# Edge ranking within receiving blocks shared between the vector and GpSimd engines, with a two-buffer running count

A Trainium2 kernel in raw Bass, reviewed for correctness before it was run.

## The reference

~~~python
import numpy as np
import jax
import jax.numpy as jnp
def _softmax(x, axis=-1):
    return jax.nn.softmax(x, axis=axis)
def _gelu(x):
    return jax.nn.gelu(x, approximate=True)
def _silu(x):
    return jax.nn.silu(x)
def _sigmoid(x):
    return jax.nn.sigmoid(x)
def _layernorm(x, axis=-1, eps=1e-05):
    m = jnp.mean(x, axis=axis, keepdims=True)
    v = jnp.var(x, axis=axis, keepdims=True)
    return (x - m) / jnp.sqrt(v + eps)
def _scatter_add(tgt, idx, src, axis=0):
    return tgt.at[idx].add(src)
def _segment_sum(src, seg, n):
    return jax.ops.segment_sum(src, seg, n)
kernel_name = 'mk_gps_d1_gnn_r8_44b1e4'
def setup_inputs(seed: int=0):
    np.random.seed(seed)
    _w = jnp.asarray
    def _rec_inputs():
        import jax
        import jax.numpy as jnp
        _gk = jax.random.key(seed)
        x = -0.0006008 + 1.001 * jax.random.normal(jax.random.fold_in(_gk, 1), (1250, 512), jnp.float32)
        src = jax.random.randint(jax.random.fold_in(_gk, 2), (40000,), 0, 1250, jnp.int32)
        dst = jax.random.randint(jax.random.fold_in(_gk, 3), (40000,), 0, 1250, jnp.int32)
        _o = jnp.argsort(dst, stable=True)
        src = src[_o]
        dst = dst[_o]
        edge_attr_20 = jax.random.uniform(jax.random.fold_in(_gk, 12), (40000, 20), jnp.float32, 0.0, 0.999999)
        edge_attr_3 = -0.0005747 + 0.998114 * jax.random.normal(jax.random.fold_in(_gk, 13), (40000, 3), jnp.float32)
        edge_weight = jax.random.uniform(jax.random.fold_in(_gk, 14), (40000,), jnp.float32, 0.0, 0.999973)
        return (x, src, dst, edge_attr_20, edge_attr_3, edge_weight)
    x, src, dst, edge_attr_20, edge_attr_3, edge_weight = _rec_inputs()
    def _L0_gnn_setup():
        import jax, jax.numpy as jnp
        import numpy as np
        N_ATOMS = 625
        N_EDGES = 6250
        C = 128
        F = 128
        N_RBF = 20
        LOG2 = float(np.log(2.0))
        Y0 = float(1.0 / np.sqrt(4.0 * np.pi))
        Y1_SCALE = float(np.sqrt(3.0 / (4.0 * np.pi)))
        def shifted_softplus(x):
            return jax.nn.softplus(x) - LOG2
        def _forward(x, idx_i, idx_j, f_ij, rcut_ij, r_ij, W_in2f_s, W_in2f_v, Wf1, bf1, Wf2, bf2, W1_s, W1_v, W2_s, W2_v):
            n = x.shape[0]
            e = r_ij.shape[0]
            xs = x[:, :C] @ (W_in2f_s / np.sqrt(C))
            xv = jnp.einsum('nci,cf->nfi', x[:, C:].reshape(n, C, 3), W_in2f_v) / np.sqrt(C)
            sj = xs[idx_j]
            vj = xv[idx_j]
            u = r_ij / jnp.linalg.norm(r_ij, axis=-1, keepdims=True)
            Yv = Y1_SCALE * u
            o0a = sj * Y0
            o0b = jnp.einsum('efi,ei->ef', vj, Yv) / np.sqrt(3.0)
            s2 = jnp.stack([o0a, o0b], axis=-1).reshape(e, 2 * F)
            ova = sj[:, :, None] * Yv[:, None, :]
            ovb = vj * Y0
            v2 = jnp.stack([ova, ovb], axis=2)
            w1 = jnp.cross(vj, Yv[:, None, :]) / np.sqrt(2.0)
            ax, ay, az = (vj[..., 0], vj[..., 1], vj[..., 2])
            bx, by, bz = (Yv[:, None, 0], Yv[:, None, 1], Yv[:, None, 2])
            t = jnp.stack([(ax * by + ay * bx) / np.sqrt(2.0), (ay * bz + az * by) / np.sqrt(2.0), (2.0 * az * bz - ax * bx - ay * by) / np.sqrt(6.0), (az * bx + ax * bz) / np.sqrt(2.0), (ax * bx - ay * by) / np.sqrt(2.0)], axis=-1)
            h = shifted_softplus(f_ij @ Wf1 + bf1)
            W = (h @ Wf2 + bf2) * rcut_ij[:, None]
            m_s = s2 * W[:, :2 * F]
            m_v = (v2.reshape(e, 2 * F, 3) * W[:, 2 * F:4 * F, None]).reshape(e, 6 * F)
            m_w = (w1 * W[:, 4 * F:5 * F, None]).reshape(e, 3 * F)
            m_t = (t * W[:, 5 * F:6 * F, None]).reshape(e, 5 * F)
            x_ij = jnp.concatenate([m_s, m_v, m_w, m_t], axis=1)
            agg = jax.ops.segment_sum(x_ij, idx_i, num_segments=n)
            S = agg[:, :2 * F] @ (W1_s / np.sqrt(2 * F))
            V = jnp.einsum('nmi,mc->nci', agg[:, 2 * F:8 * F].reshape(n, 2 * F, 3), W1_v) / np.sqrt(2 * F)
            S = shifted_softplus(S)
            S = S @ (W2_s / np.sqrt(C))
            V = jnp.einsum('nci,cd->ndi', V, W2_v) / np.sqrt(C)
            return jnp.concatenate([S, V.reshape(n, 3 * C)], axis=1)
        key = jax.random.key(seed)
        ks = jax.random.split(key, 16)
        f32 = jnp.float32
        x = jax.random.normal(ks[0], (N_ATOMS, 4 * C), f32)
        idx_i = jnp.sort(jax.random.randint(ks[1], (N_EDGES,), 0, N_ATOMS))
        idx_j = jax.random.randint(ks[2], (N_EDGES,), 0, N_ATOMS)
        f_ij = jax.random.uniform(ks[3], (N_EDGES, N_RBF), f32)
        rcut_ij = jax.random.uniform(ks[4], (N_EDGES,), f32)
        r_ij = jax.random.normal(ks[5], (N_EDGES, 3), f32)
        W_in2f_s = jax.random.normal(ks[6], (C, F), f32)
        W_in2f_v = jax.random.normal(ks[7], (C, F), f32)
        Wf1 = jax.random.normal(ks[8], (N_RBF, F), f32) / np.sqrt(N_RBF)
        bf1 = 0.1 * jax.random.normal(ks[9], (F,), f32)
        Wf2 = jax.random.normal(ks[10], (F, 6 * F), f32) / np.sqrt(F)
        bf2 = 0.1 * jax.random.normal(ks[11], (6 * F,), f32)
        W1_s = jax.random.normal(ks[12], (2 * F, C), f32)
        W1_v = jax.random.normal(ks[13], (2 * F, C), f32)
        W2_s = jax.random.normal(ks[14], (C, C), f32)
        W2_v = jax.random.normal(ks[15], (C, C), f32)
        return dict(x=x, idx_i=idx_i, idx_j=idx_j, f_ij=f_ij, rcut_ij=rcut_ij, r_ij=r_ij, W_in2f_s=W_in2f_s, W_in2f_v=W_in2f_v, Wf1=Wf1, bf1=bf1, Wf2=Wf2, bf2=bf2, W1_s=W1_s, W1_v=W1_v, W2_s=W2_s, W2_v=W2_v)
    _L0_gnn_all = _L0_gnn_setup()
    _L0_gnn_in = {k: v for k, v in _L0_gnn_all.items() if k in ('W_in2f_s', 'W_in2f_v', 'Wf1', 'bf1', 'Wf2', 'bf2', 'W1_s', 'W1_v', 'W2_s', 'W2_v')}
    del _L0_gnn_all
    def _L0_mix_setup():
        import jax, jax.numpy as jnp
        import numpy as np
        HEADS = 8
        DIM_HEAD = 64
        key = jax.random.key(seed)
        ks = jax.random.split(key, 6)
        dim = 512
        inner = HEADS * DIM_HEAD
        x = jax.random.normal(ks[0], (4, 512, dim), dtype=jnp.float32)
        s = 1.0 / np.sqrt(dim)
        Wq = jax.random.normal(ks[1], (dim, inner), dtype=jnp.float32) * s
        Wk = jax.random.normal(ks[2], (dim, inner), dtype=jnp.float32) * s
        Wv = jax.random.normal(ks[3], (dim, inner), dtype=jnp.float32) * s
        Wo = jax.random.normal(ks[4], (inner, dim), dtype=jnp.float32) * (1.0 / np.sqrt(inner))
        bo = jax.random.normal(ks[5], (dim,), dtype=jnp.float32) * 0.01
        return {'x': x, 'Wq': Wq, 'Wk': Wk, 'Wv': Wv, 'Wo': Wo, 'bo': bo}
    _L0_mix_all = _L0_mix_setup()
    _L0_mix_in = {k: v for k, v in _L0_mix_all.items() if k in ('Wq', 'Wk', 'Wv', 'Wo', 'bo')}
    del _L0_mix_all
    def _L0_ffn_setup():
        import jax, jax.numpy as jnp
        import numpy as np
        B, C, IN_LEN, OUT_LEN, E, TOP_K, N_I = (1, 1024, 512, 512, 8, 2, 16)
        key = jax.random.key(seed)
        ks = jax.random.split(key, 8)
        w = lambda k, shape, sc=0.02: jax.random.normal(k, shape, dtype=jnp.float32) * sc
        return {'x': jax.random.normal(ks[0], (B, C, IN_LEN), dtype=jnp.float32), 'Ins_tk': jax.random.normal(ks[1], (B, N_I, OUT_LEN), dtype=jnp.float32), 'gate_w': w(ks[2], (IN_LEN, E)), 'expert_w': w(ks[3], (E, IN_LEN, OUT_LEN)), 'expert_b': jnp.zeros((E, OUT_LEN), dtype=jnp.float32), 'gamma_w': w(ks[4], (E, OUT_LEN)), 'beta_w': w(ks[5], (E, OUT_LEN, OUT_LEN)), 'rmod_w': w(ks[6], (OUT_LEN, E))}
    _L0_ffn_all = _L0_ffn_setup()
    _L0_ffn_in = {k: v for k, v in _L0_ffn_all.items() if k in ('Ins_tk', 'gate_w', 'expert_w', 'expert_b', 'gamma_w', 'beta_w', 'rmod_w')}
    del _L0_ffn_all
    return {'x': x, 'src': src, 'dst': dst, 'edge_attr_20': edge_attr_20, 'edge_attr_3': edge_attr_3, 'edge_weight': edge_weight, 'L0_gnn_W_in2f_s': _L0_gnn_in['W_in2f_s'], 'L0_gnn_W_in2f_v': _L0_gnn_in['W_in2f_v'], 'L0_gnn_Wf1': _L0_gnn_in['Wf1'], 'L0_gnn_bf1': _L0_gnn_in['bf1'], 'L0_gnn_Wf2': _L0_gnn_in['Wf2'], 'L0_gnn_bf2': _L0_gnn_in['bf2'], 'L0_gnn_W1_s': _L0_gnn_in['W1_s'], 'L0_gnn_W1_v': _L0_gnn_in['W1_v'], 'L0_gnn_W2_s': _L0_gnn_in['W2_s'], 'L0_gnn_W2_v': _L0_gnn_in['W2_v'], 'L0_mix_Wq': _L0_mix_in['Wq'], 'L0_mix_Wk': _L0_mix_in['Wk'], 'L0_mix_Wv': _L0_mix_in['Wv'], 'L0_mix_Wo': _L0_mix_in['Wo'], 'L0_mix_bo': _L0_mix_in['bo'], 'L0_ffn_Ins_tk': _L0_ffn_in['Ins_tk'], 'L0_ffn_gate_w': _L0_ffn_in['gate_w'], 'L0_ffn_expert_w': _L0_ffn_in['expert_w'], 'L0_ffn_expert_b': _L0_ffn_in['expert_b'], 'L0_ffn_gamma_w': _L0_ffn_in['gamma_w'], 'L0_ffn_beta_w': _L0_ffn_in['beta_w'], 'L0_ffn_rmod_w': _L0_ffn_in['rmod_w']}
def reference(x, src, dst, edge_attr_20, edge_attr_3, edge_weight, L0_gnn_W_in2f_s, L0_gnn_W_in2f_v, L0_gnn_Wf1, L0_gnn_bf1, L0_gnn_Wf2, L0_gnn_bf2, L0_gnn_W1_s, L0_gnn_W1_v, L0_gnn_W2_s, L0_gnn_W2_v, L0_mix_Wq, L0_mix_Wk, L0_mix_Wv, L0_mix_Wo, L0_mix_bo, L0_ffn_Ins_tk, L0_ffn_gate_w, L0_ffn_expert_w, L0_ffn_expert_b, L0_ffn_gamma_w, L0_ffn_beta_w, L0_ffn_rmod_w):
    import jax
    import jax.numpy as jnp
    def _L0_gnn_ref(x, idx_i, idx_j, f_ij, rcut_ij, r_ij, W_in2f_s, W_in2f_v, Wf1, bf1, Wf2, bf2, W1_s, W1_v, W2_s, W2_v):
        import jax, jax.numpy as jnp
        import numpy as np
        N_ATOMS = 625
        N_EDGES = 6250
        C = 128
        F = 128
        N_RBF = 20
        LOG2 = float(np.log(2.0))
        Y0 = float(1.0 / np.sqrt(4.0 * np.pi))
        Y1_SCALE = float(np.sqrt(3.0 / (4.0 * np.pi)))
        def shifted_softplus(x):
            return jax.nn.softplus(x) - LOG2
        def _forward(x, idx_i, idx_j, f_ij, rcut_ij, r_ij, W_in2f_s, W_in2f_v, Wf1, bf1, Wf2, bf2, W1_s, W1_v, W2_s, W2_v):
            n = x.shape[0]
            e = r_ij.shape[0]
            xs = x[:, :C] @ (W_in2f_s / np.sqrt(C))
            xv = jnp.einsum('nci,cf->nfi', x[:, C:].reshape(n, C, 3), W_in2f_v) / np.sqrt(C)
            sj = xs[idx_j]
            vj = xv[idx_j]
            u = r_ij / jnp.linalg.norm(r_ij, axis=-1, keepdims=True)
            Yv = Y1_SCALE * u
            o0a = sj * Y0
            o0b = jnp.einsum('efi,ei->ef', vj, Yv) / np.sqrt(3.0)
            s2 = jnp.stack([o0a, o0b], axis=-1).reshape(e, 2 * F)
            ova = sj[:, :, None] * Yv[:, None, :]
            ovb = vj * Y0
            v2 = jnp.stack([ova, ovb], axis=2)
            w1 = jnp.cross(vj, Yv[:, None, :]) / np.sqrt(2.0)
            ax, ay, az = (vj[..., 0], vj[..., 1], vj[..., 2])
            bx, by, bz = (Yv[:, None, 0], Yv[:, None, 1], Yv[:, None, 2])
            t = jnp.stack([(ax * by + ay * bx) / np.sqrt(2.0), (ay * bz + az * by) / np.sqrt(2.0), (2.0 * az * bz - ax * bx - ay * by) / np.sqrt(6.0), (az * bx + ax * bz) / np.sqrt(2.0), (ax * bx - ay * by) / np.sqrt(2.0)], axis=-1)
            h = shifted_softplus(f_ij @ Wf1 + bf1)
            W = (h @ Wf2 + bf2) * rcut_ij[:, None]
            m_s = s2 * W[:, :2 * F]
            m_v = (v2.reshape(e, 2 * F, 3) * W[:, 2 * F:4 * F, None]).reshape(e, 6 * F)
            m_w = (w1 * W[:, 4 * F:5 * F, None]).reshape(e, 3 * F)
            m_t = (t * W[:, 5 * F:6 * F, None]).reshape(e, 5 * F)
            x_ij = jnp.concatenate([m_s, m_v, m_w, m_t], axis=1)
            agg = jax.ops.segment_sum(x_ij, idx_i, num_segments=n)
            S = agg[:, :2 * F] @ (W1_s / np.sqrt(2 * F))
            V = jnp.einsum('nmi,mc->nci', agg[:, 2 * F:8 * F].reshape(n, 2 * F, 3), W1_v) / np.sqrt(2 * F)
            S = shifted_softplus(S)
            S = S @ (W2_s / np.sqrt(C))
            V = jnp.einsum('nci,cd->ndi', V, W2_v) / np.sqrt(C)
            return jnp.concatenate([S, V.reshape(n, 3 * C)], axis=1)
        return _forward(x, idx_i, idx_j, f_ij, rcut_ij, r_ij, W_in2f_s, W_in2f_v, Wf1, bf1, Wf2, bf2, W1_s, W1_v, W2_s, W2_v)
    def _L0_mix_ref(x, Wq, Wk, Wv, Wo, bo):
        import jax, jax.numpy as jnp
        import numpy as np
        HEADS = 8
        DIM_HEAD = 64
        b, n, _ = x.shape
        h, d = (HEADS, DIM_HEAD)
        q = (x @ Wq).reshape(b, n, h, d).transpose(0, 2, 1, 3)
        k = (x @ Wk).reshape(b, n, h, d).transpose(0, 2, 1, 3)
        v = (x @ Wv).reshape(b, n, h, d).transpose(0, 2, 1, 3)
        q = jax.nn.softmax(q, axis=-1)
        k = jax.nn.softmax(k, axis=-1)
        context = jnp.einsum('bhnd,bhne->bhde', k, v)
        out = jnp.einsum('bhnd,bhde->bhne', q, context)
        out = out.transpose(0, 2, 1, 3).reshape(b, n, h * d)
        return out @ Wo + bo
    def _L0_ffn_ref(x, Ins_tk, gate_w, expert_w, expert_b, gamma_w, beta_w, rmod_w):
        import jax, jax.numpy as jnp
        import numpy as np
        B, C, IN_LEN, OUT_LEN, E, TOP_K, N_I = (1, 1024, 512, 512, 8, 2, 16)
        Bx, Cx, L = x.shape
        xf = x.reshape(-1, L)
        ins = Ins_tk[0]
        router_gamma = jnp.mean(ins @ rmod_w, axis=0)
        logits = xf @ gate_w + router_gamma
        probs = jax.nn.softmax(logits.astype(jnp.float32), axis=-1)
        rw, sel = jax.lax.top_k(probs, TOP_K)
        combine = jnp.sum(jax.nn.one_hot(sel, E, dtype=rw.dtype) * rw[..., None], axis=1)
        gam = jnp.mean(ins @ gamma_w.T, axis=0)
        bet = jnp.einsum('nh,ehd->ed', ins, beta_w) / N_I
        eo = jnp.einsum('nl,eld->end', xf, expert_w) + expert_b[:, None, :]
        mod = gam[:, None, None] * eo + bet[:, None, :]
        out = jnp.einsum('ne,end->nd', combine, mod)
        return out.reshape(Bx, Cx, OUT_LEN)
    xn = _layernorm(x, axis=-1)
    x = x + _L0_gnn_ref(xn, src, dst, edge_attr_20, edge_weight, edge_attr_3, L0_gnn_W_in2f_s, L0_gnn_W_in2f_v, L0_gnn_Wf1, L0_gnn_bf1, L0_gnn_Wf2, L0_gnn_bf2, L0_gnn_W1_s, L0_gnn_W1_v, L0_gnn_W2_s, L0_gnn_W2_v) + _L0_mix_ref(xn[None], L0_mix_Wq, L0_mix_Wk, L0_mix_Wv, L0_mix_Wo, L0_mix_bo)[0]
    x = x + _L0_ffn_ref(_layernorm(x, axis=-1)[None], L0_ffn_Ins_tk, L0_ffn_gate_w, L0_ffn_expert_w, L0_ffn_expert_b, L0_ffn_gamma_w, L0_ffn_beta_w, L0_ffn_rmod_w)[0]
    return x
_drawn_inputs = setup_inputs
def setup_inputs(seed=0):
    import zlib
    import numpy as np
    out = dict(_drawn_inputs(seed))
    spreads = {'L0_ffn_expert_b': (0.0, 0.8)}
    factors = {'L0_mix_bo': 6.336,
     'L0_ffn_expert_w': 3.934,
     'L0_ffn_gamma_w': 5.064,
     'L0_ffn_rmod_w': 4.401}
    for name, (base, spread) in spreads.items():
        noise = np.random.default_rng([zlib.crc32(name.encode()), seed]).standard_normal(out[name].shape)
        drawn = base * np.exp(spread * noise) if base else spread * noise
        out[name] = jnp.asarray(drawn.astype(out[name].dtype))
    for name, factor in factors.items():
        out[name] = (out[name] * factor).astype(out[name].dtype)
    return out
~~~

## The kernel before

This version passed the check below.

Parts that the change does not touch are left out, as marked.

~~~python
from contextlib import ExitStack
import numpy as np
import concourse.bass as bass
from concourse import mybir
F32 = mybir.dt.float32
F32R = mybir.dt.float32r
BF16 = mybir.dt.bfloat16
I32 = mybir.dt.int32
ALU = mybir.AluOpType
ACT = mybir.ActivationFunctionType
AX_X = mybir.AxisListType.X
ds = bass.ds
P = 128
GROUP = 512
TPQ = GROUP // P
QPI = 4
STEP = 4
RING = 4
EPS = 1e-5
def upto(i, per, j):
    return i * per + (j + 1)
def whole(i, s, n):
# ... lines 23 to 25 left out
def gps_layer(nc, x, src, dst, edge_attr_20, edge_attr_3, edge_weight, W_in2f_s, W_in2f_v, Wf1, bf1, Wf2, bf2,
              W1_s, W1_v, W2_s, W2_v, Wq, Wk, Wv, Wo, bo, Ins_tk, gate_w, expert_w, expert_b, gamma_w, beta_w,
              rmod_w, out):
    N, D = x.shape
    E, R = edge_attr_20.shape
    C = W_in2f_s.shape[0]
    KD = D // P
    NB = 10
    NT = N // NB
    HEADS, DH = 8, 64
    X8, OUT = expert_w.shape[0], expert_w.shape[2]
    NI = Ins_tk.shape[1]
    HALF = GROUP // 2
    PAIRS = NB
    QUADS = -(-((E + NB * (HALF - 1)) // HALF - PAIRS) // 2)
    GROUPS = QUADS + PAIRS
    NCOL = QUADS * TPQ + PAIRS * TPQ // 2
    FULL = E // P
    REM = E - FULL * P
    RC1 = FULL + 1
    SPARE = NCOL - FULL
    REC = 4 * C + 8
    COLS = RING * STEP
    STEPS = -(-RC1 // STEP)
    LOOPED = STEPS * STEP
    MSG = 8 * C
    Y0 = float(1.0 / np.sqrt(4.0 * np.pi))
    assert NB * NT == N and NT <= P and C == P and RC1 <= LOOPED <= NCOL and REM % 32 == 0 and OUT == D
    rec_dram = nc.dram_tensor("edge_records", [NCOL * P, REC], F32, kind="Internal").ap()
    SLOTS = (2 * N + X8 * (P - 1)) // P
    REGION = NB * P
    xs_dram = nc.dram_tensor("expert_inputs", [X8 * REGION + 2 * NB * (P - NT), D], F32, kind="Internal").ap()
    ys_dram = nc.dram_tensor("expert_outputs", [SLOTS * P, D], F32, kind="Internal").ap()
    tab_dram = nc.dram_tensor("node_table", [N, 4 * C], F32, kind="Internal").ap()
    ctx = ExitStack()
    with ctx:
        def sb(name, shape, dt=F32):
            return ctx.enter_context(nc.sbuf_tensor(name, shape, dt))
        def sem(name):
            return ctx.enter_context(nc.semaphore(name))
        def sems(name, n):
            return [sem(f"{name}{k}") for k in range(n)]
        PS = ctx.enter_context(nc.psum_tensor("PS", [P, 8, 512], F32))
        X = sb("X", [P, NB, D])
        ident = sb("ident", [P, P])
        iota_f = sb("iota_f", [P, P])
        ones = sb("ones", [P, 320])
        ltri = sb("ltri", [P, P])
        w1s = sb("w1s", [P, 2, C])
# ... lines 75 to 87 left out
        smq, smk = small[:, 144:152], small[:, 152:160]
        cnt = small[:, 160:170]
        tot = small[:, 170:180]
        pref = small[:, 180:190]
# ... lines 92 to 110 left out
        RR = sb("RR", [P, r2_words + r1_words])
# ... lines 112 to 118 left out
        XTQ = r2(NB * KD * NT).rearrange("p (t k n) -> p t k n", t=NB, k=KD)
        meta = r2(LOOPED * 8).rearrange("p (c m) -> p c m", m=8)
        posi = r2(NCOL).bitcast(I32)
        CHUNK = 8
        CHUNKS = -(-STEPS // CHUNK)
# ... lines 124 to 131 left out
        b2_rows = r2(4 * C)
        b2_at = at[0]
        r2(4 * C)
        WQ = r2(KD * D).rearrange("p (k n) -> p k n", k=KD)
        MO = WQ
        r1_base = r2_base + 4 * r2_words
        def rounded(name, word, shape, base=r1_base):
            return nc.alloc_sbuf_tensor_at(name, shape, F32R, offset=base + 4 * word)
        fT = rounded("fT", fT_at, [P, 2, 512], r2_base)
        Fst = rounded("feature_columns", fst_at, [P, 2, STEP, P], r2_base)
        def feature_halves(m):
            return Fst[:, m % 2, :, :].rearrange("p c (g w) -> p c g w", g=2)
        def twice(columns):
            return columns.unsqueeze(2).to_broadcast([P, STEP, 2, R])
        class Carve:
            def __init__(self, start=0):
                self.at = start
            def __call__(self, words):
                a = self.at
                self.at += words
                assert self.at <= r1_words, self.at
                return R1[:, a:a + words]
        acc_at = r1_words - NB * MSG
        c1 = Carve(2 * D)
        WV = c1(KD * D).rearrange("p (k n) -> p k n", k=KD)
        XNS = 4
        XN = c1(XNS * D).rearrange("p (s n) -> p s n", s=XNS)
        TAB = c1(2 * D).rearrange("p (s n) -> p s n", s=2)
        wsv = c1(2 * C).rearrange("p (w n) -> p w n", w=2)
        rraw = c1(RC1 * 3).rearrange("p (c i) -> p c i", i=3)
        rtmp = c1(RC1 * 3).rearrange("p (c i) -> p c i", i=3)
        ssq, inv = c1(RC1), c1(RC1)
        dsti = c1(RC1).bitcast(I32)
        two_rows = c1(P)
        c1_early = c1.at
        c1 = Carve(2 * D + COLS * REC + COLS + 4 * 512 + 2 * P)
        empty = c1(REC)
        blank = empty[:, 0:D]
        sorted_at = c1.at
        rcut = c1(RC1)
        srci = c1(RC1).bitcast(I32)
        srcf, bkt, rnk, tA, tB = [c1(RC1) for _ in range(5)]
        listed_at = c1.at
        tC, tD = [c1(RC1) for _ in range(2)]
        kd, pd = c1(SPARE), c1(SPARE)
        passed = c1(SPARE * 2 * NB).rearrange("p (c b) -> p c b", b=2 * NB)
        WK = c1(KD * D).rearrange("p (k n) -> p k n", k=KD)
        wo = WK
        assert c1.at <= acc_at
        c1.at = acc_at
        vn_at = c1.at
        VN = c1(NB * D).rearrange("p (t n) -> p t n", t=NB)
        kn_at = c1.at
        KN = c1(2 * D).rearrange("p (s n) -> p s n", s=2)
        QW = c1(D)
        ctxT = c1(KD * P).rearrange("p (k n) -> p k n", k=KD)
        bo_b = c1(D)
        ZW, ZPAD = 96, 104
        one_row = c1(ZPAD)
        assert X8 - 1 + ZW <= ZPAD
        mi_at = c1.at
        mi_bc = c1(KD * P).rearrange("p (k n) -> p k n", k=KD)
        ins_sb = c1(D)[0:NI, :]
        rows2 = c1(2 * D).rearrange("p (s n) -> p s n", s=2)
        gam_row, be_row = rows2[0:X8, 0, :], rows2[0:X8, 1, :]
        gamT = c1(KD * X8).rearrange("p (k e) -> p k e", k=KD)
        rmod = c1(KD * X8).rearrange("p (k e) -> p k e", k=KD)
        BSL = 2
        bslot = [R1[:, vn_at + n * KD * D:vn_at + (n + 1) * KD * D].rearrange("p (k n) -> p k n", k=KD)
                 for n in range(BSL)]
        assert BSL * KD <= NB
        bsum_at = [sorted_at, sorted_at + D, sorted_at + 2 * D, listed_at, listed_at + D, mi_at, mi_at + D, mi_at + 2 * D]
        assert sorted_at + 3 * D <= sorted_at + 5 * RC1 and listed_at + 2 * D <= listed_at + 2 * RC1 + 2 * SPARE * (NB + 1)
        bsum = [R1[:, w:w + D] for w in bsum_at]
        acc = R1[:, acc_at:r1_words]
        wf2_high = rounded("wf2_high", 0, [P, 4, C])
        wf2_low = rounded("wf2_low", D, [P, 4, C])
        c2 = Carve(2 * D)
        ST = c2(COLS * REC).rearrange("p (s r) -> p s r", r=REC)
        idxst = c2(COLS).bitcast(I32)
        hidden_at = c2.at
        h_high = rounded("h_high", c2.at, [P, 2, 512])
        h_low = rounded("h_low", c2.at + 1024, [P, 2, 512])
        c2(2048)
        wf1_parts = rounded("wf1_parts", c2.at, [P, P])
        c2(P)
        assert c1_early <= c2.at - P <= acc_at
        in_hidden = 4 * 512 // RC1
        mask_at = [hidden_at + b * RC1 if b < in_hidden else kn_at + (b - in_hidden) * RC1 for b in range(NB)]
        assert c1_early <= hidden_at and (NB - in_hidden) * RC1 <= 3 * D
        block_mask = [R1[:, w:w + RC1] for w in mask_at]
        RBS, GBS, MBS, OHS, PSS = 6, 5, 2, 3, 4
        GROWS, MROWS = 5, 7
# ... lines 225 to 229 left out
        GB = below(GBS * TPQ * GROWS * C).rearrange("p (s t k n) -> p s t k n", s=GBS, t=TPQ, k=GROWS)
        RB = below(RBS * TPQ * REC).rearrange("p (s t r) -> p s t r", s=RBS, t=TPQ)
        OH = below(OHS * TPQ * P).rearrange("p (s t n) -> p s t n", s=OHS, t=TPQ)
        MB = below(MBS * TPQ * MROWS * C).rearrange("p (s t k n) -> p s t k n", s=MBS, t=TPQ, k=MROWS)
# ... lines 234 to 237 left out
        MIX = [(t + 7) % NB for t in range(NB)]
        LATE_RECORDS = 4
# ... lines 240 to 249 left out
        XGS, YBS = 4, 4
        c4 = Late()
        AT = c4(2 * 8 * P).rearrange("p (s k n) -> p s k n", s=2, k=8)
# ... lines 253 to 261 left out
        XF = c4(NB * D).rearrange("p (t n) -> p t n", t=NB)
        XG = RR[:, XF_at:XF_at + XGS * D].rearrange("p (s n) -> p s n", s=XGS)
        YB = RR[:, XF_at + XGS * D:XF_at + (XGS + YBS) * D].rearrange("p (s n) -> p s n", s=YBS)
# ... lines 265 to 282 left out
        MORE = SLOTS - X8
# ... lines 284 to 292 left out
        WR = nc.alloc_sbuf_tensor_at("expert_w_raw", [P, X8 * KD * OUT], F32, offset=r2_base + 4 * WL_at)
        we_high = rounded("expert_w_high", WH_at, [P, X8 * KD * OUT], r2_base)
        we_low = rounded("expert_w_low", WL_at, [P, X8 * KD * OUT], r2_base)
        YG = RR[:, WH_at:WH_at + 2 * NB * D].rearrange("p (t k n) -> p t k n", t=NB, k=2)
        wf1 = sb("wf1", [P, P])
        wf2 = sb("wf2", [P, 4, C])
        wf2raw = tz[:, 0, :]
        b2raw = tz[0:2, 1, :]
        b2f, b2scr = hT[0:2, 0, :], hT[0:2, 1, :]
        b2hi = rounded("b2_high", fT_at, [2, 512], r2_base)
        b2hl = rounded("b2_parts", b2_at, [P, 4 * C], r2_base)
        ones2 = sb("ones_in_two_rows", [P, P], F32R)
        ident_r = sb("ident_rounded", [P, P], F32R)
        def beta_slot(e):
            return 0 if e == 0 else (e + 1) % BSL
        def beta_round(e):
            return len([b for b in range(e) if beta_slot(b) == beta_slot(e)])
        def landed(c):
            return 16 * STEP * len(range(c, STEPS, RING))
        def tiles_in(q):
            return TPQ if q < QUADS else TPQ // 2
        def tiles(q):
            return sum(tiles_in(u) for u in range(q))
        def gathers(q):
            return 16 * sum(tiles_in(u) for u in range(q % GBS, q + 1, GBS))
        def all_gathers(k):
            return 16 * sum(tiles_in(u) for u in range(k, GROUPS, GBS))
        consts = sem("constants_ready")
        pool_step = sem("pool_step")
        dve_step = sem("dve_step")
        x_in = sems("x_in", 2)
        wsv_in, wqkv_in, wo_in = sem("wsv_in"), sems("wqkv_in", 3), sem("wo_in")
        bo_in, ffn_small_in, w12_in = sem("bo_in"), sem("ffn_small_in"), sem("w12_in")
        edge_in, f_in, rcut_in, wf_in, b2_in = sem("edge_in"), sems("f_in", 2), sem("rcut_in"), sem("wf_in"), sem("b2_in")
        edge_zero = sem("edge_buffers_filled")
        regions_blank = sem("expert_regions_blank")
        w_ordered, w_rounded = sem("filter_weights_ordered"), sem("filter_weights_rounded")
        nrm_inv, dirs_ready = sem("inverse_norms_ready"), sem("directions_ready")
        var_ready, std_ready, nrm_sq, nrm_root = sem("var_ready"), sem("std_ready"), sem("norm_sq"), sem("norm_root")
        xn_ready = sem("xn_ready")
        xT_psum, xT_ready = sem("xT_psum"), sem("xT_ready")
        tab_psum, tab_ready, tab_out = sem("table_psum"), sem("table_ready"), sems("table_out", 2)
        q_psum, k_psum, v_psum = sem("q_psum"), sem("k_psum"), sem("v_psum")
        q_shift, k_shift, q_exp, k_exp = sem("q_shifted"), sem("k_shifted"), sem("q_exp"), sem("k_exp")
        q_norm, k_norm, v_ready = sem("q_normal"), sem("k_normal"), sem("v_ready")
        qT_psum, qT_ready = sem("qT_psum"), sem("qT_ready")
        counts_ready, counts_psum = sem("counts_ready"), sem("counts_psum")
        counts_read, places_ready = sem("counts_read"), sem("spare_places_ready")
        spare_bases = sem("spare_bases_ready")
        moments, squares = sem("row_means"), sem("row_squares")
        empty_ready, empty_scattered = sem("empty_record_ready"), sem("empty_scattered")
        ctx_psum, ctx_ready = sem("context_psum"), sem("context_added")
        mo_psum, mo_ready = sem("context_wo_psum"), sem("context_wo_ready")
        y_psum, mix_added = sem("mix_psum"), sem("mix_added")
        mi_psum, z_ready = sem("ins_mean_psum"), sem("ins_mean_spread")
        gamT_ready = sem("gammaT_ready")
        gam_psum, gam_read = sem("gamma_psum"), sem("gamma_read")
        beta_in, beta_used, beta_psum = sems("beta_in", BSL), sem("beta_used"), sem("beta_psum")
        router_ready = sem("router_ready")
        staged, f_staged = sem("edge_columns_staged"), sem("f_staged")
        f_used = sem("f_transposed")
        f_high = sem("f_high_staged")
        fT_ready, z_psum, h_ready = sem("fT_ready"), sem("z_psum"), sem("h_ready")
        log_stage = sem("log_stage")
        hh_ready, hl_ready = sem("h_high_ready"), sem("h_low_ready")
        wf2_l = sem("wf2_low_ready")
        w_psum, w_act, w_dve = sem("filter_psum"), sem("filter_by_act"), sem("filter_by_dve")
        b2_psum, b2_ready = sem("b2_psum"), sem("b2_rows_ready")
        scattered = sems("step_scattered", RING)
        indirect_turn = sem("indirect_turn")
        rec_in = sems("record_in", RBS)
        gathered = sems("quad_gathered", GBS)
        acc_zero = sem("sums_zeroed")
        g_ready, pc_ready = sem("filtered_scalar_ready"), sem("direction_products_ready")
        dot_sum, b_ready = sem("dot_sum"), sem("message_b")
        onehot, d_ready = sem("onehot_ready"), sem("message_d")
        summed, flushed = sem("tile_summed"), sem("group_added")
        we_in = [(wqkv_in[0], 32), (wqkv_in[1], 32), (wqkv_in[2], 32), (wsv_in, 32), (wo_in, 16), (bo_in, 16),
                 (ffn_small_in, 64), (w12_in, 16 * 5)]
        we_split_h, we_split_l = sem("expert_w_high_ready"), sem("expert_w_low_ready")
        aT_psum, aT_ready = sem("sumsT_psum"), sem("sumsT_ready")
        sv_psum, s_abs, s_ln, s_ready, v1_ready = (sem("mixed_psum"), sem("s_abs"), sem("s_log"), sem("s_ready"),
                                                   sem("v_mixed_ready"))
        g_psum, x1_ready = sem("gnn_psum"), sem("x1_ready")
        var2_ready, std2_step = sem("var2_ready"), sem("inverse_root_step")
        rstd2_ready = sem("rstd2_ready")
        xf_ready, xfT_psum = sem("xf_ready"), sem("xfT_psum")
        xT_copied = sem("xT_copied")
        logit_psum, logit_read = sem("logit_psum"), sem("logit_read")
        sel_ready, place_psum, rows_ready = sem("choice_ready"), sem("place_psum"), sem("rows_ready")
        tables = sem("row_tables_filled")
        dispatched = sem("tokens_dispatched")
# ... lines 385 to 398 left out
        YGS = RING + 1
# ... lines 400 to 408 left out
        PLACED = [t0 + n - 1 + 3 for t0, n in batches]
        place_bank = [4 * (t % 2) + 1 for t in PLACED]
        total_bank = 7
        NODE_STEPS = PLACED[-1] + 1
        def logit_bank(t):
            return 4 * (t % 2)
        COUNT_TILE = 7
        TILE_STEP, PER = 3, 6
        CTX_STEP = TILE_STEP + PER * NB - 1
        WO_STEP = CTX_STEP + 2
        BETA_PER = 2
# ... lines 420 to 423 left out
        BB_STEP = unit_step[-1] + 1
        GOFF_STEP = WO_STEP + 1
        SPARE_FIRST = 9
        spare_step = [10 * (n + 1) for n in range(NCOL - LOOPED - SPARE_FIRST)]
        assert spare_step[-1] < STEPS
        ZERO_PARTS = NB
        assert BB_STEP < STEPS and WO_STEP + KD < BB_STEP
        SHIFT_SLOT, COMB_SLOT = X8, X8 + 4
# ... lines 432 to 555 left out
        def _(pool):
# ... lines 557 to 569 left out
            for dest, values in ((srci, src), (dsti, dst)):
                v = values.rearrange("(n o) -> n o", o=1)
                g.dma_start(dest[:, 0:FULL], values[0:P * FULL].rearrange("(p c) -> p c", p=P)).then_inc(edge_in, 16)
                g.dma_start(dest[0:REM, FULL:RC1], v[P * FULL:E, :]).then_inc(edge_in, 16)
            step(g.memset(ones[:, :], 1.0))
            step(g.memset(ident[:, :], 0.0))
            step(g.affine_select(out=ident[:, :], in_=ident[:, :], compare_op=ALU.not_equal, fill=1.0, base=0,
                                 pattern=[[-1, P]], channel_multiplier=1))
            step(g.affine_select(out=ltri[:, :], in_=ones[:, 0:P], compare_op=ALU.is_gt, fill=0.0, base=0,
                                 pattern=[[1, P]], channel_multiplier=-1))
            g.iota(iota_f[:, :], pattern=[[1, P]], base=0, channel_multiplier=0,
                   allow_small_or_imprecise_dtypes=True).then_inc(consts, 1)
            g.memset(meta[:, :, :], 0.0)
            g.iota(kd[:, :], pattern=[[P, SPARE]], base=-REM, channel_multiplier=1,
                   allow_small_or_imprecise_dtypes=True).then_inc(consts, 1)
            g.memset(rcut[:, :], 0.0).then_inc(edge_zero, 1)
            step(g.memset(wf1[:, :], 0.0))
            pool.wait_ge(edge_zero, 2)
            g.dma_start(rcut[:, 0:FULL], edge_weight[0:P * FULL].rearrange("(p c) -> p c", p=P)).then_inc(rcut_in, 16)
            g.dma_start(rcut[0:REM, FULL:RC1], edge_weight.rearrange("(n o) -> n o", o=1)[P * FULL:E, :])\
                .then_inc(rcut_in, 16)
            g.dma_start(wf2raw, Wf2[:, 0:4 * C]).then_inc(wf_in, 16)
            g.dma_start(b2raw, bf2.rearrange("(o n) -> o n", o=1)[:, 0:4 * C].to_broadcast([2, 4 * C]))\
                .then_inc(b2_in, 16)
            for part in range(4):
                g.dma_start(wf1[32 * part:32 * part + R, :], Wf1).then_inc(wf_in, 16)
            for part in range(2):
                g.dma_start(wf1[P // 2 * part + R:P // 2 * part + R + 1, :], bf1.rearrange("(o n) -> o n", o=1))\
                    .then_inc(wf_in, 16)
            pool.wait_ge(edge_in, 16 * 6)
            step(g.tensor_tensor(rtmp, rraw, rraw, ALU.mult))
            step(g.tensor_tensor(ssq, rtmp[:, :, 0], rtmp[:, :, 1], ALU.add))
            g.tensor_tensor(ssq, ssq, rtmp[:, :, 2], ALU.add).then_inc(nrm_sq, 1)
            step(g.memset(Fst[:, :, :, :].bitcast(F32), 0.0))
            for half_of in range(2):
                g.memset(Fst[:, :, :, P // 2 * half_of + R:P // 2 * half_of + R + 1].bitcast(F32), 1.0)
            g.memset(b2hl[:, :].bitcast(F32), 0.0)
            g.affine_select(out=two_rows, in_=ones[:, 0:P], compare_op=ALU.is_gt, fill=0.0, base=2, pattern=[[0, P]],
                            channel_multiplier=-1)
            g.affine_select(out=tie, in_=ones[:, 0:X8 * X8].rearrange("p (a b) -> p a b", b=X8), compare_op=ALU.is_gt,
                            fill=0.0, base=0, pattern=[[1, X8], [-1, X8]], channel_multiplier=0)
            g.iota(goff[:, :], pattern=[[1, GROUPS]], base=0, channel_multiplier=0)
            g.memset(ctxT[:, :, :].rearrange("p k n -> p (k n)"), 0.0).then_inc(consts, 1)
            g.memset(empty, 0.0).then_inc(empty_ready, 1)
            pool.wait_ge(b2_in, 16)
            pool.wait_ge(wf_in, 16 * 7)
            w4 = wf2raw.rearrange("p (g f a) -> p g a f", g=2, a=2)
            r4 = b2raw.rearrange("p (g f a) -> p g a f", g=2, a=2)
            for gr in range(2):
                g.tensor_copy(wf2[:, 1 - gr:4:2, :], w4[:, gr])
                last = g.tensor_copy(b2f.rearrange("p (a g f) -> p a g f", a=2, g=2)[:, :, 1 - gr, :], r4[:, gr])
            step(last)
            step(g.tensor_scalar(wf2[:, 0, :], wf2[:, 0, :], float(np.sqrt(3.0)), None, ALU.mult))
            g.tensor_scalar(b2f[:, 0:C], b2f[:, 0:C], float(np.sqrt(3.0)), None, ALU.mult).then_inc(w_ordered, 1)
            pool.wait_ge(w_rounded, 2)
            pool.wait_ge(w_ordered, 1)
            step(g.tensor_scalar(b2scr, b2hi[:, :].bitcast(F32), ident[0:2, 1:2], None, ALU.mult))
            g.tensor_tensor(b2f, b2f, b2scr, ALU.subtract).then_inc(w_ordered, 1)
            pool.wait_ge(nrm_inv, 1)
            g.tensor_tensor(meta[:, 0:RC1, 0:3], rraw, inv.unsqueeze(2).to_broadcast([P, RC1, 3]), ALU.mult)\
                .then_inc(dirs_ready, 1)
            def spare_record(c):
                g.indirect_dma_start(out=rec_dram, out_offset=bass.IndirectOffsetOnAxis(ap=posi[:, c:c + 1], axis=0),
                                     in_=empty, in_offset=None).then_inc(empty_scattered, 16)
            def scatter(i, c):
                for j in range(c * STEP, (c + 1) * STEP):
                    if j % STEP == 0:
                        pool.wait_ge(w_act, upto(i, RING, c))
                    else:
                        pool.wait_ge(w_dve, upto(i, RING * (STEP - 1), c * (STEP - 1) + j % STEP - 1))
                    pool.wait_ge(staged, upto(i, RING, c))
                    pool.sem_inc(indirect_turn, 1)
                    place = bass.IndirectOffsetOnAxis(ap=idxst[:, j:j + 1], axis=0)
                    g.indirect_dma_start(out=rec_dram, out_offset=place,
                                         in_=ST[:, j, :], in_offset=None).then_inc(scattered[c], 16)
            def spare_places():
                pool.wait_ge(spare_bases, 1)
                step(g.tensor_tensor(passed, kd.unsqueeze(2).to_broadcast([P, SPARE, 2 * NB]),
                                     cpad.unsqueeze(1).to_broadcast([P, SPARE, 2 * NB]), ALU.subtract))
                step(g.tensor_scalar(passed, passed, 0.0, 1.0, ALU.max, ALU.min))
                step(g.tensor_tensor(passed, passed, fill.unsqueeze(1).to_broadcast([P, SPARE, 2 * NB]), ALU.mult))
                step(g.tensor_tensor(passed[:, :, 0:NB], passed[:, :, 0:NB], passed[:, :, NB:2 * NB], ALU.add))
                step(g.tensor_tensor(passed[:, :, 0:4], passed[:, :, 0:4], passed[:, :, 4:8], ALU.add))
                step(g.tensor_tensor(passed[:, :, 0:2], passed[:, :, 0:2], passed[:, :, 2:4], ALU.add))
                step(g.tensor_tensor(passed[:, :, 0:2], passed[:, :, 0:2], passed[:, :, 8:10], ALU.add))
                step(g.tensor_tensor(pd, passed[:, :, 0], passed[:, :, 1], ALU.add))
                step(g.tensor_tensor(pd, pd, kd, ALU.add))
                step(g.tensor_copy(posi[REM:P, FULL:RC1], pd[REM:P, 0:1]))
                g.tensor_copy(posi[:, RC1:NCOL], pd[:, 1:SPARE]).then_inc(places_ready, 1)
                pool.wait_ge(places_ready, 1)
            spare_places()
            pool.wait_ge(empty_ready, 1)
            for n in range(SPARE_FIRST):
                spare_record(LOOPED + n)
            for m in range(STEPS):
                scatter(m // RING, m % RING)
                if m in spare_step:
                    spare_record(LOOPED + SPARE_FIRST + spare_step.index(m))
            for q in range(GROUPS):
# ... lines 669 to 970 left out
                                     ACT.Copy).then_inc(combT_ready, 1)
        @block.vector
        def _(dve):
            v = nc.vector
            steps = [0]
            def step(ins):
                steps[0] += 1
                ins.then_inc(dve_step, 1)
                dve.wait_ge(dve_step, steps[0])
            def statistics(ts, part):
                dve.wait_ge(x_in[part], 32)
                for t in ts:
                    last = v.bn_stats(stats[0:NT, t, :], X[0:NT, t, :])
                step(last)
                for t in ts:
                    last = v.bn_aggr(aggr[0:NT, t, :], stats[0:NT, t, :])
                step(last)
                cols = slice(ts[0], ts[-1] + 1)
                v.tensor_scalar(var_eps[0:NT, cols], aggr[0:NT, cols, 1], EPS, None, ALU.add).then_inc(var_ready, 1)
                step(v.tensor_copy(mean[0:NT, cols], aggr[0:NT, cols, 0]))
            def inverse_root(ts, part):
                cols = slice(ts[0], ts[-1] + 1)
                dve.wait_ge(std_ready, part + 1)
                step(v.reciprocal(rstd[0:NT, cols], rstd[0:NT, cols]))
            def normal(t):
                if t >= XNS:
                    dve.wait_ge(xT_psum, t - XNS + 1)
                v.tensor_scalar(XN[0:NT, t % XNS, :], X[0:NT, t, :], mean[0:NT, t:t + 1], rstd[0:NT, t:t + 1],
                                ALU.subtract if t < 2 else ALU.add, ALU.mult).then_inc(xn_ready, 1)
            v.memset(eps_col, EPS)
            step(v.memset(half[:, 0:1], 0.5))
            statistics(range(0, 2), 0)
            inverse_root(range(0, 2), 0)
            normal(0)
            normal(1)
            def receiving_blocks():
                step(v.tensor_copy(srcf, srci))
                step(v.memset(srcf[REM:P, FULL:RC1], 1e6))
                step(v.tensor_scalar(tA, srcf, -float((NT - 1) // 2), 1.0 / NT, ALU.add, ALU.mult))
                step(v.tensor_scalar(tB, tA, 1.5 * 2.0 ** 23, None, ALU.add))
                step(v.tensor_scalar(bkt, tB, -1.5 * 2.0 ** 23, None, ALU.add))
                v.scalar_tensor_tensor(meta[:, 0:RC1, 3], bkt, -float(NT), srcf, ALU.mult, ALU.add)
                step(v.memset(rnk, 0.0))
            def count_block(t):
                mask = block_mask[t]
                step(v.tensor_scalar(mask, bkt, float(t), None, ALU.is_equal))
                step(v.tensor_tensor_scan(tB, ones[:, 0:RC1], mask, 0.0, ALU.mult, ALU.add))
                v.tensor_copy(cnt[:, t:t + 1], tB[:, RC1 - 1:RC1]).then_inc(counts_ready, 1)
                step(v.tensor_tensor(tC, mask, tB, ALU.mult))
                step(v.tensor_tensor(rnk, rnk, tC, ALU.add))
            def block_bases():
                dve.wait_ge(counts_psum, 1)
                step(v.tensor_copy(pref, PS[:, 7, 0:NB]))
                v.tensor_copy(tot, PS[:, 7, NB:2 * NB]).then_inc(counts_read, 1)
                dve.wait_ge(counts_read, 1)
                step(v.tensor_scalar(ints[:, 0:NB], tot, float(HALF - 1), None, ALU.add))
                step(v.tensor_scalar(ints[:, 0:NB], ints[:, 0:NB], HALF.bit_length() - 1, None, ALU.arith_shift_right))
                step(v.tensor_copy(halves, ints[:, 0:NB]))
                step(v.tensor_scalar(ints[:, 0:NB], ints[:, 0:NB], 1, None, ALU.arith_shift_right))
                step(v.tensor_copy(ngf, ints[:, 0:NB]))
                step(v.tensor_tensor_scan(endg, ones[:, 0:NB], ngf, 0.0, ALU.mult, ALU.add))
                step(v.tensor_tensor(startq, endg, ngf, ALU.subtract))
                v.tensor_scalar(startq, startq, float(QUADS), None, ALU.min)
                step(v.tensor_scalar(endg, endg, float(QUADS), None, ALU.min))
                step(v.tensor_tensor(ngf, endg, startq, ALU.subtract))
                step(v.scalar_tensor_tensor(npair, ngf, -2.0, halves, ALU.mult, ALU.add))
                step(v.tensor_tensor_scan(endp, ones[:, 0:NB], npair, 0.0, ALU.mult, ALU.add))
                step(v.tensor_tensor(startp, endp, npair, ALU.subtract))
                v.scalar_tensor_tensor(packed, startp, float(P), endg, ALU.mult, ALU.add)
                v.tensor_scalar(first[:, 0:NB], startq, float(GROUP), None, ALU.mult)
                v.tensor_scalar(first[:, NB:2 * NB], startp, float(HALF), float(QUADS * GROUP), ALU.mult, ALU.add)
                step(v.scalar_tensor_tensor(fill[:, 0:NB], ngf, float(GROUP), tot, ALU.mult, ALU.min))
                v.scalar_tensor_tensor(off, pref, -1.0, first[:, 0:NB], ALU.add, ALU.add)
                step(v.tensor_tensor(fill[:, NB:2 * NB], tot, fill[:, 0:NB], ALU.subtract))
                step(v.tensor_tensor_scan(filled, ones[:, 0:2 * NB], fill, 0.0, ALU.mult, ALU.add))
                step(v.tensor_tensor(cpad, first, filled, ALU.subtract))
                v.scalar_tensor_tensor(cpad, cpad, -1.0, fill, ALU.add, ALU.add).then_inc(spare_bases, 1)
            def places_in_blocks():
                for b in range(NB):
                    if b:
                        step(v.scalar_tensor_tensor(srcf, block_mask[b], packed[:, b:b + 1], srcf, ALU.mult, ALU.add))
                    else:
                        step(v.tensor_scalar(srcf, block_mask[b], packed[:, b:b + 1], None, ALU.mult))
                for b in range(NB):
                    step(v.scalar_tensor_tensor(rnk, block_mask[b], off[:, b:b + 1], rnk, ALU.mult, ALU.add))
            def pair_places():
                step(v.tensor_copy(srci, srcf))
                step(v.tensor_scalar(srci, srci, P.bit_length() - 1, None, ALU.arith_shift_right))
                step(v.tensor_copy(tB, srci))
                step(v.scalar_tensor_tensor(srcf, tB, -float(P), srcf, ALU.mult, ALU.add))
                v.scalar_tensor_tensor(tA, srcf, float(GROUP), rnk, ALU.mult, ALU.is_le)
                step(v.scalar_tensor_tensor(tB, srcf, -2.0, tB, ALU.mult, ALU.add))
                step(v.tensor_scalar(tB, tB, float(HALF), float(QUADS * GROUP), ALU.mult, ALU.add))
                step(v.tensor_tensor(tB, tB, tA, ALU.mult))
                step(v.tensor_tensor(rnk, rnk, tB, ALU.add))
                v.tensor_copy(posi[:, 0:FULL], rnk[:, 0:FULL])
                step(v.tensor_copy(posi[0:REM, FULL:RC1], rnk[0:REM, FULL:RC1]))
            def shift(bank, dst, mx, psum_ready, t, signal):
                dve.wait_ge(psum_ready, t + 1)
# ... lines 1070 to 1117 left out
            v.tensor_tensor(wf2_low[:, :, :], wf2[:, :, :], wf2_high[:, :, :].bitcast(F32), ALU.subtract)\
                .then_inc(wf2_l, 1)
            step(v.tensor_copy(meta[:, 0:RC1, 4].bitcast(I32), dsti))
            dve.wait_ge(nrm_root, 1)
            v.reciprocal(inv, inv).then_inc(nrm_inv, 1)
            dve.wait_ge(rcut_in, 32)
            step(v.tensor_copy(meta[:, 0:RC1, 5], rcut))
            block_bases()
            places_in_blocks()
# ... lines 1127 to 1209 left out
            def group_offsets():
                step(v.tensor_copy(tA[:, 0:GROUPS], goff[:, :]))
                step(v.tensor_scalar(tB[:, 0:QUADS], tA[:, 0:QUADS], endg[:, 0:1], None, ALU.is_ge))
                for b in range(1, NB - 1):
                    step(v.scalar_tensor_tensor(tB[:, 0:QUADS], tA[:, 0:QUADS], endg[:, b:b + 1], tB[:, 0:QUADS],
                                                ALU.is_ge, ALU.add))
                step(v.tensor_scalar(tA[:, QUADS:GROUPS], tA[:, QUADS:GROUPS], -float(QUADS), None, ALU.add))
                step(v.tensor_scalar(tB[:, QUADS:GROUPS], tA[:, QUADS:GROUPS], endp[:, 0:1], None, ALU.is_ge))
                for b in range(1, NB - 1):
                    step(v.scalar_tensor_tensor(tB[:, QUADS:GROUPS], tA[:, QUADS:GROUPS], endp[:, b:b + 1],
                                                tB[:, QUADS:GROUPS], ALU.is_ge, ALU.add))
                step(v.tensor_scalar(goff[:, :], tB[:, 0:GROUPS], float(MSG), None, ALU.mult))
            def zero_sums(n):
                words = NB * MSG // ZERO_PARTS
# ... lines 1224 to 1430 left out
            def slot_tables():
# ... lines 1432 to 1436 left out
                step(v.tensor_scalar(eslot, eslot, 1.0, -1.0, ALU.max, ALU.add))
                step(v.tensor_tensor_scan(eend, ones[:, 0:X8], eslot, 0.0, ALU.mult, ALU.add))
                v.scalar_tensor_tensor(elast, etot, -1.0, region0, ALU.add, ALU.add)
                step(v.tensor_tensor(efirst, eslot, eend, ALU.subtract))
# ... lines 1441 to 1543 left out
        def _(pe):
# ... lines 1545 to 1557 left out
            for t in range(NB):
# ... lines 1559 to 1579 left out
                if t == COUNT_TILE:
                    pe.wait_ge(counts_ready, NB)
                    te.matmul(PS[:, 7, 0:NB], ltri[:, :], cnt, start=True, stop=True)
                    te.matmul(PS[:, 7, NB:2 * NB], ones[:, 0:P], cnt, start=True, stop=True).then_inc(counts_psum, 1)
            pe.wait_ge(counts_read, 1)
            pe.wait_ge(xT_ready, NB)
# ... lines 1586 to 1623 left out
            def router_inputs():
                pe.wait_ge(ffn_small_in, 64)
                for k in range(KD):
                    te.matmul(PS[:, 7, k:k + 1], ins_sb[:, k * P:(k + 1) * P], ones[0:NI, 0:1], start=True, stop=True)
                for k in range(KD):
                    last = te.transpose(PS[:, 7, (k + 1) * X8:(k + 2) * X8], gam_row[:, k * P:(k + 1) * P],
# ... lines 1630 to 1815 left out
            def earlier_choices(b):
# ... lines 1817 to 1822 left out
                te.matmul(PS[0:NT, place_bank[b], 0:n * X8], ltri[0:NT, 0:NT], chosen, start=True, stop=False)
                te.matmul(PS[0:NT, place_bank[b], 0:n * X8], ones[0:NT, 0:NT], passed, start=False, stop=True)\
                    .then_inc(place_psum, 1)
                if b == len(batches) - 1:
                    pe.wait_ge(xT_copied, NB)
                    te.matmul(PS[:, total_bank, 0:X8], ones[0:NT, 0:P], cum[0:NT, NB, :], start=True, stop=True)\
                        .then_inc(total_psum, 1)
            pe.wait_ge(flushed, GROUPS)
# ... lines 1831 to 1891 left out
_INS = ["x", "src", "dst", "edge_attr_20", "edge_attr_3", "edge_weight", "L0_gnn_W_in2f_s", "L0_gnn_W_in2f_v",
# ... lines 1893 to 1895 left out
def kernel(**inputs):
# ... lines 1897 to 1900 left out
    for name in _INS:
        a = np.ascontiguousarray(inputs[name])
        arrays[f"in_{name}"] = a
        args.append(nc.dram_tensor(f"in_{name}", a.shape, mybir.dt.from_np(a.dtype), kind="ExternalInput").ap())
    shape = tuple(np.shape(inputs["x"]))
    args.append(nc.dram_tensor("out_0", shape, F32, kind="ExternalOutput").ap())
# ... lines 1907 to 1909 left out
~~~

## The change

For each of the ten receiving blocks, the vector engine builds a mask, scans it into a running count and copies out the block total. The masked multiply and the accumulation into `rnk` move to GpSimd, so two of the four full-width vector operations per block come off a busy engine. The running count alternates between `tB` and `tD`, which lets the vector engine scan the next block while GpSimd ranks the previous one. `counts_ready` hands a block over, and the new `ranks_added` semaphore hands its buffer back.

~~~diff
--- before.py
+++ after.py
@@ -172,8 +172,9 @@
         srci = c1(RC1).bitcast(I32)
         srcf, bkt, rnk, tA, tB = [c1(RC1) for _ in range(5)]
         listed_at = c1.at
         tC, tD = [c1(RC1) for _ in range(2)]
+        running_count = [tB, tD]
         kd, pd = c1(SPARE), c1(SPARE)
         passed = c1(SPARE * 2 * NB).rearrange("p (c b) -> p c b", b=2 * NB)
         WK = c1(KD * D).rearrange("p (k n) -> p k n", k=KD)
         wo = WK
@@ -336,8 +337,9 @@
         q_shift, k_shift, q_exp, k_exp = sem("q_shifted"), sem("k_shifted"), sem("q_exp"), sem("k_exp")
         q_norm, k_norm, v_ready = sem("q_normal"), sem("k_normal"), sem("v_ready")
         qT_psum, qT_ready = sem("qT_psum"), sem("qT_ready")
         counts_ready, counts_psum = sem("counts_ready"), sem("counts_psum")
+        ranks_added = sem("block_ranks_added")
         counts_read, places_ready = sem("counts_read"), sem("spare_places_ready")
         spare_bases = sem("spare_bases_ready")
         moments, squares = sem("row_means"), sem("row_squares")
         empty_ready, empty_scattered = sem("empty_record_ready"), sem("empty_scattered")
@@ -620,8 +622,13 @@
                 last = g.tensor_copy(b2f.rearrange("p (a g f) -> p a g f", a=2, g=2)[:, :, 1 - gr, :], r4[:, gr])
             step(last)
             step(g.tensor_scalar(wf2[:, 0, :], wf2[:, 0, :], float(np.sqrt(3.0)), None, ALU.mult))
             g.tensor_scalar(b2f[:, 0:C], b2f[:, 0:C], float(np.sqrt(3.0)), None, ALU.mult).then_inc(w_ordered, 1)
+            for t in range(NB):
+                pool.wait_ge(counts_ready, t + 1)
+                step(g.tensor_tensor(tC, block_mask[t], running_count[t % 2], ALU.mult))
+                g.tensor_tensor(rnk, rnk, tC, ALU.add).then_inc(ranks_added, 1)
+                pool.wait_ge(ranks_added, t + 1)
             pool.wait_ge(w_rounded, 2)
             pool.wait_ge(w_ordered, 1)
             step(g.tensor_scalar(b2scr, b2hi[:, :].bitcast(F32), ident[0:2, 1:2], None, ALU.mult))
             g.tensor_tensor(b2f, b2f, b2scr, ALU.subtract).then_inc(w_ordered, 1)
@@ -1011,14 +1018,14 @@
                 step(v.tensor_scalar(bkt, tB, -1.5 * 2.0 ** 23, None, ALU.add))
                 v.scalar_tensor_tensor(meta[:, 0:RC1, 3], bkt, -float(NT), srcf, ALU.mult, ALU.add)
                 step(v.memset(rnk, 0.0))
             def count_block(t):
-                mask = block_mask[t]
+                mask, running = block_mask[t], running_count[t % 2]
                 step(v.tensor_scalar(mask, bkt, float(t), None, ALU.is_equal))
-                step(v.tensor_tensor_scan(tB, ones[:, 0:RC1], mask, 0.0, ALU.mult, ALU.add))
-                v.tensor_copy(cnt[:, t:t + 1], tB[:, RC1 - 1:RC1]).then_inc(counts_ready, 1)
-                step(v.tensor_tensor(tC, mask, tB, ALU.mult))
-                step(v.tensor_tensor(rnk, rnk, tC, ALU.add))
+                if t >= 2:
+                    dve.wait_ge(ranks_added, t - 1)
+                step(v.tensor_tensor_scan(running, ones[:, 0:RC1], mask, 0.0, ALU.mult, ALU.add))
+                v.tensor_copy(cnt[:, t:t + 1], running[:, RC1 - 1:RC1]).then_inc(counts_ready, 1)
             def block_bases():
                 dve.wait_ge(counts_psum, 1)
                 step(v.tensor_copy(pref, PS[:, 7, 0:NB]))
                 v.tensor_copy(tot, PS[:, 7, NB:2 * NB]).then_inc(counts_read, 1)
~~~

## The check

The check is the build for the chip, then a run in the instruction-level simulator with its race detector on. The run must end, and the outputs must be finite and agree with the reference within bounds. The ways it can end:

A. it passes
B. a data race: two accesses to the same memory (SBUF, PSUM or DRAM) that nothing orders, a PSUM bank conflict among them
C. a semaphore race: a wait that different increments can meet, or an increment or clear that is not ordered with a wait and can change what the wait sees
D. deadlock or hang: instructions wait on each other for ever, whether the build finds the cycle, the simulator stops, or the run times out
E. NaN or inf turns up in an output or on the way
F. wrong values: finite, but they differ from the reference by more than the check allows
G. a read of memory that was never written or still holds another tile's data, or an access out of bounds
H. the build refuses the kernel: no space, an operand or instruction that the hardware rules do not allow, or a check of the builder such as low-precision accumulation
I. the chip stops the program with an error

## The review, before the run

Sizes: E = 40000, so FULL = 312, REM = 64 and RC1 = 313. NB = 10, so each engine makes ten trips.

**Handoff from vector to GpSimd, safe.** The mask and the scan are each wrapped in `step`. `counts_ready` is carried by the later `tensor_copy` into `cnt`. At `pool.wait_ge(counts_ready, t + 1)`, both `block_mask[t]` and `running_count[t % 2]` are therefore complete. `step(v.memset(rnk, 0.0))` comes before the first count, so GpSimd's first read of `rnk` is initialised and ordered.

**Buffer reuse inside the loop, safe.** The scan of block t overwrites the buffer of block t-2. GpSimd finishes that block with the (t-1)th increment, and `dve.wait_ge(ranks_added, t - 1)` matches this. Block 2 waits for 1 and block 9 waits for 8. The vector engine's own read of the last column of `running` comes before `counts_ready`, so it is ordered as well.

**GpSimd internal order, safe.** The product into `tC` is a `step`. The add into `rnk` increments `ranks_added`, which GpSimd then waits for before `tC` or `rnk` is touched again.

**Semaphore values, safe.** `ranks_added` has one producer and ends at 10. `counts_ready` still ends at 10, which serves PE's `pe.wait_ge(counts_ready, NB)`. Both `step` counters follow their call counts.

**Space and operands, safe.** `tD` was already carved, and no other use of that name is visible. The masks must already survive until `places_in_blocks`, so their overlays on the hidden and KN areas are no new danger. The GpSimd operands are fp32 in SBUF with equal shapes.

**End of the loop, least trusted.** The largest value of `ranks_added` that the vector engine awaits is 8. The rank additions for blocks 8 and 9 are never awaited directly. `places_in_blocks` then runs `scalar_tensor_tensor(rnk, block_mask[b], off[:, b:b + 1], rnk, ...)`, which reads and writes the same `rnk` that GpSimd is still updating. Before the change, both parties were the vector engine, ordered by `step`.

The visible waits in between do not close the gap:
- `wf2_low` needs `wf2` and `wf2_high`; GpSimd's first `w_ordered` increment is issued before the new loop.
- `nrm_root` descends from `nrm_sq`, which GpSimd also issues before the loop.
- `rcut_in` belongs to DMAs issued earlier.
- `counts_psum` follows PE's wait on `counts_ready`, which the vector engine itself increments before GpSimd ranks the block.
- `counts_read` is the vector engine's own.

None of these implies `ranks_added >= 9` or 10. `pair_places` later overwrites `tB`, the running buffer of block 8, with the same doubt.

An indirect edge could exist if the vector engine, in the omitted lines before `wf2_low`, waits for something GpSimd produces after the loop. The candidate is the second `w_ordered` increment, which serves the low part of the bias. Nothing visible requires the vector engine to take that value before `places_in_blocks`. `dirs_ready` also comes after the loop, but no wait on it appears before the `rnk` update. If the likely timing holds, the numbers could still come out right, since GpSimd probably finishes during `block_bases`. A detector that looks for ordering would report the pair anyway.

**Deadlock.** The handshake alone has no cycle: block t waits for rank t-2, which needs only count t-2. GpSimd now holds back the second `w_ordered` until all ten counts exist. That would close a cycle only if an omitted ACT or vector wait on it precedes count 9. The bias chain looks later than the counts, so this is a smaller risk.

**Numerics.** The ranks are small integers, exact in fp32, and the order of addition is unchanged.

Chances: A 23, B 63, C 1, D 8, E 0, F 3, G 1, H 1, I 0.

Forecast: B.

## The result

The version failed with a data race.

~~~text
RaceCondition: Single-core race (core 0)
READ(RR) without proper synchronization with prior op WRITE(RR) which is Pool instruction #71, but this READ is only synchronized with Pool instructions through #67.
Prior Instruction I-902 :  PL TensorTensor wait:S[pool_step]>=20 out=[dt.float32@RR_set+29820:[[44224, 128], [1, 313]]] in=[dt.float32@RR_set+29820:[[44224, 128], [1, 313]], dt.float32@RR_set+30759:[[44224, 128], [1, 313]]] op=AluOpType.add  update:S[block_ranks_added]++1
Current Instruction I-8127 : DVE TensorScalarPtr wait:S[dve_step]>=63 out=[dt.float32@RR_set+29820:[[44224, 128], [1, 313]]] in=[dt.float32@RR_set+25744:[[44224, 128], [1, 313]], dt.float32@small_set+220:[[640, 128], [1, 1]], dt.float32@RR_set+29820:[[44224, 128], [1, 313]]] op0=AluOpType.mult reverse0=False op1=AluOpType.add reverse1=False apply_transpose=False is_tensor_scalar_addr=False is_scalar_tensor_tensor=True is_tensor_tensor_scan=False negate_second_output=False  update:S[dve_step]++1
~~~

## The repair

A later version passed the same check. Against the failing version:

~~~diff
--- before.py
+++ after.py
@@ -1047,18 +1047,19 @@
                 v.tensor_scalar(first[:, 0:NB], startq, float(GROUP), None, ALU.mult)
                 v.tensor_scalar(first[:, NB:2 * NB], startp, float(HALF), float(QUADS * GROUP), ALU.mult, ALU.add)
                 step(v.scalar_tensor_tensor(fill[:, 0:NB], ngf, float(GROUP), tot, ALU.mult, ALU.min))
                 v.scalar_tensor_tensor(off, pref, -1.0, first[:, 0:NB], ALU.add, ALU.add)
                 step(v.tensor_tensor(fill[:, NB:2 * NB], tot, fill[:, 0:NB], ALU.subtract))
                 step(v.tensor_tensor_scan(filled, ones[:, 0:2 * NB], fill, 0.0, ALU.mult, ALU.add))
                 step(v.tensor_tensor(cpad, first, filled, ALU.subtract))
                 v.scalar_tensor_tensor(cpad, cpad, -1.0, fill, ALU.add, ALU.add).then_inc(spare_bases, 1)
             def places_in_blocks():
+                dve.wait_ge(ranks_added, NB)
                 for b in range(NB):
                     if b:
                         step(v.scalar_tensor_tensor(srcf, block_mask[b], packed[:, b:b + 1], srcf, ALU.mult, ALU.add))
                     else:
                         step(v.tensor_scalar(srcf, block_mask[b], packed[:, b:b + 1], None, ALU.mult))
                 for b in range(NB):
                     step(v.scalar_tensor_tensor(rnk, block_mask[b], off[:, b:b + 1], rnk, ALU.mult, ALU.add))
             def pair_places():
                 step(v.tensor_copy(srci, srcf))
~~~

## Why

**What moved.** Before the change, the vector engine did every visible update of `rnk`, each wrapped in `step`, so each one waited for the last. The change gives the accumulation to GpSimd: `g.tensor_tensor(rnk, rnk, tC, ALU.add).then_inc(ranks_added, 1)`. The later consumer, `step(v.scalar_tensor_tensor(rnk, block_mask[b], off[:, b:b + 1], rnk, ALU.mult, ALU.add))` in `places_in_blocks`, stays on the vector engine. `step` orders that instruction only behind other vector instructions.

**Where the handshake stops.** The vector engine learns of GpSimd's progress through `dve.wait_ge(ranks_added, t - 1)`. That wait protects the two running-count buffers, so it is two blocks behind by design. On the last trip, t = 9, it asks for 8, which means the addition for block 7. The additions for blocks 8 and 9 come later, and no visible vector wait covers them. `pool.wait_ge(ranks_added, t + 1)` orders only GpSimd.

**The message, counted out.**
- The Pool write is the add of block 9. Its `wait:S[pool_step]>=20` fits: the visible GpSimd code before the loop has ten `step` calls, and the loop adds one per trip, so the tenth trip waits for 20.
- The instruction numbers agree. With two compute instructions per trip, #71 is the add of block 9 and #67 the add of block 7. "Only synchronized with Pool instructions through #67" is the wait for 8.
- The input at `RR_set+30759` lies 3 × 313 words past `rnk` at 29820, across `rnk`, `tA` and `tB`, which makes it `tC`.
- The vector instruction is the b = 0 trip of the second loop in `places_in_blocks`. The mask at 25744 lies 4076 words below `rnk`. From the carving, `hidden_at` lies 4·512 + 2·128 + 520 = 2824 words below `sorted_at`, and `rnk` lies 4 × 313 = 1252 above it. The sum is 4076, so the mask is `block_mask[0]`.

Between the count of block 9 and that read, `block_bases` waits for `counts_psum`. PE's wait there is met by `counts_ready`, which the vector engine raises itself before GpSimd ranks the block. The message also shows that nothing in the omitted lines carried the vector engine past #67.

**The repair.** Its only line is `dve.wait_ge(ranks_added, NB)` at the head of `places_in_blocks`. `ranks_added` has one producer and reaches 10 only when the add for block 9 is complete. The wait therefore puts all ten GpSimd updates before the vector engine's first read of `rnk` and before all its visible writes of `rnk` after the memset. This is a cure: it supplies the missing dependency, and it leaves the division of work and the two buffers as they were.

The same wait puts GpSimd's last reads of `tB`, `tD` and the masks before everything the vector engine does afterwards, including the overwrite of `tB` in `pair_places`. It adds no cycle: in its ten trips GpSimd waits for no other engine except through `counts_ready`, which the vector engine has already raised ten times, and the version with the wait ran to its end.

The first loop of `places_in_blocks` does not touch `rnk`, so the wait could stand between the two loops (not run).

**Not settled.** The run does not show whether the values would have been wrong, nor whether `tB` or the mask storage would have been reported next, since only one race is printed.

## On a chip

It could do harm on a chip: both engines read, modify and write `rnk`, so an overlap could lose a block's ranks or its offset and send records to wrong places. The Trainium skill's "Trainium Architecture — The Big Picture" says that engines run in parallel and that unsynchronised concurrent access to the same memory is a real hazard. No run shows whether GpSimd would ever be late enough: the vector engine has all of `block_bases` and the first loop of `places_in_blocks` to do in between.

## The review in hindsight

The review was right in letter and in place. The deciding step was to compare the largest awaited value with the number of increments: "The largest value of `ranks_added` that the vector engine awaits is 8." It then followed `rnk` to its next user and tested each visible wait in between for an edge from GpSimd. The message confirms this with its "through #67".

One item was closed too quickly. The review called the mask overlays "no new danger" because the masks must already survive until `places_in_blocks`. The change made GpSimd a second reader of the masks, and its reads of blocks 8 and 9 were as unordered against the vector engine as its writes of `rnk`. A later writer of that storage ordered only behind the vector engine would have had the same gap. Nothing printed shows whether some other handoff closes it.

## What to carry to other kernels

When part of a computation moves to another engine, a handshake that recycles N buffers and is awaited only before a buffer is reused leaves the last N trips unacknowledged. Compare the highest value that the engine reusing the buffers ever awaits with the total number of increments, here 8 against 10. Then follow every tensor the moved instructions write, not only the recycled buffers, to its next reader or writer on any other engine, and every tensor they read to its next writer: `step` on the old engine no longer covers them. A wait for the full count before that reader was the whole repair here.
